# A change to a kernel

A Trainium2 kernel in raw Bass for eight cores. Each change is traced through the code before it is run; then its result is given, and at the end why.

## The inputs

From the reference program:

~~~python
kernel_name = 'mk_decoder_preln_d1_seqx_r4_9e0da5'
~~~

The reference program's inputs, by name, type and shape, before any split over the cores:

~~~text
x: float32 [32, 128, 256]
ctx_1024: float32 [32, 128, 256]
L0_attn_time_decay: float32 [256]
L0_attn_time_first: float32 [256]
L0_attn_time_mix_k: float32 [1, 1, 256]
L0_attn_time_mix_v: float32 [1, 1, 256]
L0_attn_time_mix_r: float32 [1, 1, 256]
L0_attn_W_key: float32 [256, 256]
L0_attn_W_value: float32 [256, 256]
L0_attn_W_receptance: float32 [256, 256]
L0_attn_W_output: float32 [256, 256]
L0_xattn_Wi: float32 [256, 256]
L0_xattn_bi: float32 [256]
L0_xattn_Wg: float32 [256, 256]
L0_xattn_bg: float32 [256]
L0_xattn_A: float32 [256, 256]
L0_xattn_Bm: float32 [256, 256]
L0_xattn_Wo: float32 [256, 256]
L0_xattn_bo: float32 [256]
L0_xattn_decay: float32 [1, 16, 1]
L0_ffn_w_gate: float32 [1024, 256]
L0_ffn_w_up: float32 [1024, 256]
L0_ffn_w_down: float32 [256, 1024]
~~~

## The kernel

This version passes the check below. Parts that the changes do not touch are left out, as marked.

~~~python
from collections import namedtuple
from contextlib import ExitStack
import concourse.bass as bass
from concourse import mybir
F32 = mybir.dt.float32
F16 = mybir.dt.float16
BF16 = mybir.dt.bfloat16
ALU = mybir.AluOpType
ACT = mybir.ActivationFunctionType
AX = mybir.AxisListType
CORES = 8
BATCH, T, D = 32, 128, 256
B = BATCH // CORES
INNER = 1024
P = 128
H = D // P
# ... lines 17 to 21 left out
LN_EPS = 1e-5
# ... lines 23 to 31 left out
TOKMAX = SMAX * B
Chunk = namedtuple("Chunk", "c p steps n first end seg set")
def make_chunks():
    out, t, seen = [], 0, {}
    for c, s in enumerate(STEPS):
        k = seen.get(s, 0)
        seen[s] = k + 1
        out.append(Chunk(c, c % 2, s, s * B, t, t + s, s + 1, (s, k % 2)))
        t += s
    return out
CHUNKS = make_chunks()
FIRST, SECOND, LAST = CHUNKS[0], CHUNKS[1], CHUNKS[-1]
SETS = sorted({s.set for s in CHUNKS})
# ... lines 45 to 58 left out
RING_STEPS = sorted([fill_step(j) for j in range(RING_READY, GROUPS)] + [keep_step(j) for j in range(GROUPS)]
                    + [s.end for s in CHUNKS[:-1]])
def ring_done(g):
    return 1 + RING_READY + sum(at <= g for at in RING_STEPS)
COLS = ["decay_rate", "first", "mix_k", "mix_v", "mix_r", "bi", "bg", "retain"]
def wait(eng, sem, value):
    if value > 0:
        eng.wait_ge(sem, value)
def run(step, start, pre, post, late, once, end):
    for piece, *part in start:
        piece(*part)
    for g in range(T):
        if step is not None:
            step(CHUNKS[[s.end > g for s in CHUNKS].index(True)], g)
# ... lines 73 to 75 left out
        for s in CHUNKS[:-1]:
            for at, piece, *part in (late if s.c == NCH - 2 else post):
                if s.end + at == g:
                    piece(s, *part)
        for s in CHUNKS[1:]:
# ... lines 81 to 83 left out
    for piece, *part in end:
# ... lines 85 to 93 left out
def decoder_layer(nc, x_d, ctx_d, cols_d, wk_d, wv_d, wr_d, wo_d, wi_d, wg_d, a_d, bm_d, wx_d,
                  bo_d, gate_d, up_d, down_d, out_d):
    with ExitStack() as ctx:
        def sb(name, shape, dt=F32):
            return ctx.enter_context(nc.sbuf_tensor(name, shape, dt))
        def sem(name):
            return ctx.enter_context(nc.semaphore(name))
        def sems(*names):
            return [sem(n) for n in names]
# ... lines 103 to 107 left out
        ps_a = bank("ps_a")
        ps_x = bank("ps_x")
        ps_f = bank("ps_f")
        ps_gu = pair(bank, "ps_gu")
        ps_ring = bank("ps_ring")
        cols = sb("cols", [P, len(COLS), H])
        wk, wv, wr, wo, wi, wg, wx = (sb(n, [P, H, D]) for n in ("wk", "wv", "wr", "wo", "wi", "wg", "wx"))
        w_now, w_before = ([sb(f"{n}{i}", [P, H, D]) for i in range(3)] for n in ("w_now", "w_before"))
        unmix = sb("unmix", [P, 3, H])
# ... lines 117 to 127 left out
        nhalf, eps = sb("nhalf", [P, 1]), sb("eps", [P, 1])
        magic, magic16, nmagic16 = (sb(n, [P, 1]) for n in ("magic", "magic16", "nmagic16"))
        wdec, nfirst, bgh = sb("wdec", [P, H]), sb("nfirst", [P, H]), sb("bgh", [P, H])
        def seg_tile(name, s):
            return sb(f"{name}_{s[0]}_{s[1]}", [P, H, B, s[0] + 1])
        def step_tile(name, s):
            return sb(f"{name}_{s[0]}_{s[1]}", [P, H, B, s[0]])
        dec_seg = {n: sb(f"dec_seg{n}", [P, H, B, n + 1]) for n in sorted(set(STEPS))}
        kseg, vseg, oseg, aseg, bseg, bvseg, pseg, qseg = (
            {s: seg_tile(n, s) for s in SETS}
            for n in ("kseg", "vseg", "oseg", "aseg", "bseg", "bvseg", "pseg", "qseg"))
        taur1 = step_tile("taur1", FIRST.set)
        dif = [{s: step_tile(f"dif{i}", s) for s in SETS} for i in range(3)]
        taur, ratio, fp, fq, den, rec, num, numg = (
            {s: step_tile(n, s) for s in SETS} for n in ("taur", "ratio", "fp", "fq", "den", "rec", "num", "numg"))
        cin = sb("cin", [P, H, B, T])
        ret_dec = {n: sb(f"ret_dec{n}", [P, H, B, n + 1]) for n in sorted(set(STEPS))}
        cseg, rseg = ({s: seg_tile(n, s) for s in SETS} for n in ("cseg", "rseg"))
        xin = sb("xin", [P, NCH, D])
        x2bo = sb("x2bo", [P, NCH, D])
        xn1, x2, xn2, x3, xc3, ot = (pair(sb, n, [P, D]) for n in ("xn1", "x2", "xn2", "x3", "xc3", "ot"))
# ... lines 149 to 154 stand in the diff
        xqm, xqT = pair(sb, "xqm", [P, D], F16), pair(sb, "xqT", [P, H, P], BF16)
        am3, amc, ramc, qs, sgh, hsc = (pair(sb, n, [P, 1]) for n in ("am3", "amc", "ramc", "qs", "sgh", "hsc"))
        th = pair(sb, "th", [P, UW])
        eg = pair(sb, "eg", [P, UW])
        idle = sb("idle", [P, 1])
        eg_last = sb("eg_last", [P, UNITS, UW])
        hid, hqm = sb("hid", [P, INNER]), sb("hqm", [P, INNER], F16)
        amh, amax, rmax, qh = (sb(n, [P, w]) for n, w in (("amh", UNITS), ("amax", 1), ("rmax", 1), ("qh", 1)))
# ... lines 163 to 165 left out
        ld_small, ld_ctx, ld_bo = sems("ld_small", "ld_ctx", "ld_bo")
        stored = [sem(f"stored{c}") for c in range(NCH)]
        ld_w = {n: sem(f"ld_{n}") for n in ("wk", "wv", "wr", "wo", "wi", "wg", "a", "bm", "wx")}
        ld_ffn = sems("ld_gate", "ld_up", "ld_down")
        zeroed, s_const, s_ident16, s_exp_w, s_cols, s_wdec, s_seg = sems(
            "zeroed", "s_const", "s_ident16", "s_exp_w", "s_cols", "s_wdec", "s_seg")
        s_warm, s_retdec = sem("s_warm"), sem("s_retdec")
        s_sgh, s_hsc, s_dq = sems("s_sgh", "s_hsc", "s_dq")
        s_ab, s_prep, s_ahi, s_alo = sems("s_ab", "s_prep", "s_ahi", "s_alo")
        s_wsum, s_wtot, s_wmean, s_wscale, s_wround, s_wclip, s_wq = sems(
            "s_wsum", "s_wtot", "s_wmean", "s_wscale", "s_wround", "s_wclip", "s_wq")
# ... lines 177 to 182 stand in the diff
        s_dif = sems("s_dif_decay", "s_dif_key", "s_dif_bonus")
        s_kvr = sems("s_k", "s_v", "s_r")
        s_o, s_exp, s_q, s_p, s_bv, carried_o = sems("s_o", "s_exp", "s_q", "s_p", "s_bv", "carried_o")
        carried_q, carried_p, carried_r = sems("carried_q", "carried_p", "carried_r")
        s_fq, s_den, s_rec, s_fp, s_num, s_numg, s_y = sems("s_fq", "s_den", "s_rec", "s_fp", "s_num", "s_numg", "s_y")
        pe_att, s_x2, s_x2bo, pe_xn2T = sems("pe_att", "s_x2", "s_x2bo", "pe_xn2T")
        s_csq, s_retr, s_ret, pe_inp, s_inp, pe_gate, s_tau, s_ginp = sems(
            "s_csq", "s_retr", "s_ret", "pe_inp", "s_inp", "pe_gate", "s_tau", "s_ginp")
        s_hi, s_lo, pe_rec, s_state = sems("s_hi", "s_lo", "pe_rec", "s_state")
        s_ring = sem("s_ring")
        s_taur1, s_silu = sems("s_taur1", "s_silu")
        pe_wx, s_x3, s_am3, s_amc, s_ramc, s_qs, s_xqm, pe_xqT, s_xqT = sems(
            "pe_wx", "s_x3", "s_am3", "s_amc", "s_ramc", "s_qs", "s_xqm", "pe_xqT", "s_xqT")
        pe_gu, s_th, s_eg, s_h, s_amh, s_amax, s_hmax, s_rmax, s_qh = sems(
            "pe_gu", "s_th", "s_eg", "s_h", "s_amh", "s_amax", "s_hmax", "s_rmax", "s_qh")
        pe_hqT, pe_dn, s_out = sems("pe_hqT", "pe_dn", "s_out")
# ... lines 199 to 201 left out
        def hb(t):
            return t.rearrange("p h b t -> p (h b) t")
        def flat(t):
            return t[:].rearrange("p h b t -> p (h b t)")
        def by_tb(t):
            return t.rearrange("p h b t -> p h t b")
        def tokens(t, s):
            return t[:, :, 0:s.n].rearrange("p h (t b) -> p h t b", b=B)
        def halves(ps, s):
            return ps[:, 0:H * s.n].rearrange("p (h n) -> p h n", h=H)
        def kvr_bank(s, i):
            return (ps_a, ps_f, ps_gu[0])[i] if s.c == 0 else ps_a
        def triples(first, n):
            a = first % RING * B * H * 3
            return ps_ring[:, a:a + n * B * H * 3].rearrange("p (b h i) -> p b h i", h=H, i=3)
        def spare_bank(g):
            return ps_rec[1 - CHUNKS[[s.end > g for s in CHUNKS].index(True)].p]
        def hidden_bank(s, u):
            return (*ps_gu, ps_a, ps_x)[u] if s is LAST else ps_gu[u % 2]
        def as_hbt(ps, s):
            return ps[:, 0:H * s.n].rearrange("p (h t b) -> p h b t", h=H, t=s.steps)
        def recs(chunks):
            return (len(REC_PARTS) - 1) * (chunks - 1) + 1 if chunks else 0
        def difference(eng, s, m):
            wait(eng, s_o, s.c + 1)
            before, now = hb(oseg[s.set][:, :, :, 0:s.steps]), hb(oseg[s.set][:, :, :, 1:s.seg])
            k = hb(kseg[s.set][:, :, :, 1:s.seg])
            a, b = ((before, now), (k, now), (before, k))[m]
            eng.tensor_tensor(hb(dif[m][s.set][:]), a, b, ALU.subtract).then_inc(s_dif[m], 1)
        def numerator(eng, s):
# ... lines 232 to 237 stand in the diff
            eng.tensor_tensor(tokens(yT[s.p], s), by_tb(numg[s.set][:]), by_tb(rec[s.set][:]),
                               ALU.mult).then_inc(s_y, 1)
        def normalise(eng, s, k, src, dst):
            n = s.n
            wait(eng, s_rs[k], s.c + 1)
            eng.tensor_scalar(dst, src, mv[k][s.p][0:n, 0:1], rs[k][s.p][0:n, 0:1], ALU.subtract, ALU.mult)\
                .then_inc(s_xn[k], 1)
        def norm1(eng, s):
            normalise(eng, s, 0, xin[0:s.n, s.c, :], xn1[s.p][0:s.n])
        def norm2(eng, s):
            normalise(eng, s, 1, x2[s.p][0:s.n], xn2[s.p][0:s.n])
        def gated_inp(eng, s):
            wait(eng, s_tau, s.c + 1)
            w = slice(0, s.n)
            eng.tensor_tensor(ginp[s.p][:, :, w], tau[s.p][:, :, w], inp[s.p][:, :, w], ALU.mult).then_inc(s_ginp, 1)
        def centre3(eng, s):
            wait(eng, s_mv[2], s.c + 1)
            eng.tensor_scalar(xc3[s.p][0:s.n], x3[s.p][0:s.n], mv[2][s.p][0:s.n, 0:1], None, ALU.subtract)\
                .then_inc(s_xn[2], 1)
        block = ctx.enter_context(nc.Block())
        @block.sync
        def _(sp):
            def load_x(s):
                sp.dma_start(xin[0:s.n, s.c, :], x_d[s.first * B:s.end * B]).then_inc(ld_x[s.c], 16)
            def weight(name, t, src):
# ... lines 263 to 272 stand in the diff
            weight("bm", ab, bm_d)
            sp.dma_start(bo[:], bo_d).then_inc(ld_bo, 16)
            weight("wi", wi, wi_d)
            weight("wg", wg, wg_d)
            for m, src in enumerate((gate_d, up_d, down_d)):
                sp.dma_start(w_in[:, m, :], src).then_inc(ld_ffn[m], 16)
            weight("wx", wx, wx_d)
            for s in CHUNKS[2:]:
                load_x(s)
            for s in CHUNKS:
                sp.wait_ge(s_out, s.c + 1)
                sp.dma_start(out_d[s.first * B:s.end * B], ot[s.p][0:s.n, :]).then_inc(stored[s.c], 16)
            for s in CHUNKS:
                sp.wait_ge(stored[s.c], 16)
        @block.gpsimd
        def _(pool):
            pool.memset(ident[:], 0.0).then_inc(zeroed, 1)
            pool.memset(nhalf[:], -0.5)
            pool.memset(eps[:], LN_EPS)
# ... lines 292 to 294 left out
            pool.memset(xnT[:, :, 0:B], 0.0)
            first = CHUNKS[0].set
            pool.memset(kseg[first][:, :, :, 0:1], NEG)
            pool.memset(bseg[first][:, :, :, 0:1], 0.0)
            pool.memset(bvseg[first][:, :, :, 0:1], 0.0)
# ... lines 300 to 304 left out
            pool.wait_ge(zeroed, 1)
            pool.affine_select(out=ident[:], in_=ident[:], compare_op=ALU.not_equal, fill=1.0, base=0,
                               pattern=[[-1, P]], channel_multiplier=1).then_inc(s_const, 1)
            pool.wait_ge(s_const, 1)
            pool.tensor_scalar(ident16[:], ident[:], 1.0, 0.0, ALU.mult, ALU.add).then_inc(s_ident16, 1)
            def on_pool(piece):
                return lambda s, *part: piece(pool, s, *part)
            def denominator(s):
# ... lines 313 to 323 stand in the diff
                    pool.wait_ge(s_wscale, 1)
                wait(pool, s_amc, s.c + 1)
                pool.tensor_scalar(sgh[p][0:n], amc[p][0:n], w_127[0:n, 0:1], 2.0 if s is LAST else 1.0, ALU.mult,
                                   ALU.mult).then_inc(s_sgh, 1)
                wait(pool, s_sgh, s.c + 1)
                pool.tensor_scalar(hsc[p][0:n], amc[p][0:n], w_127[0:n, 1:2],
                                   1.0 if s is LAST else sgh[p][0:n, 0:1], ALU.mult, ALU.mult).then_inc(s_hsc, 1)
            def down_scale(s):
# ... lines 332 to 336 left out
            def mix_weights_r(now):
                if now:
                    pool.wait_ge(ld_small, 16)
                    pool.wait_ge(ld_w["wr"], 16)
                else:
                    pool.wait_ge(s_unmix, 1)
                dst, done = (w_now[2], s_w_now[2]) if now else (w_before[2], s_w_before[2])
                for h in range(H):
                    share = cols[:, 4, h:h + 1] if now else unmix[:, 2, h:h + 1]
                    last = pool.tensor_scalar(dst[:, h], wr[:, h], share, 0.0, ALU.mult, ALU.add)
                last.then_inc(done, 1)
            def carry(s, t_from, t_to, ready, done):
                if s.c + 1 == NCH:
                    return
                wait(pool, ready, s.c + 1)
                pool.tensor_copy(hb(t_to[CHUNKS[s.c + 1].set][:, :, :, 0:1]),
                                 hb(t_from[s.set][:, :, :, s.steps:s.seg])).then_inc(done, 1)
# ... lines 354 to 361 stand in the diff
                pool.tensor_tensor(hb(numg[s.set][:]), hb(taur1[:]), hb(num[s.set][:]), ALU.mult).then_inc(s_numg, 1)
            def residual_bias(s):
                if s.c == 0:
                    pool.wait_ge(ld_bo, 16)
                wait(pool, s_x2, s.c + 1)
                pool.tensor_tensor(x2bo[0:s.n, s.c], x2[s.p][0:s.n], bo[0:s.n], ALU.add).then_inc(s_x2bo, 1)
            def ternary(m, j):
                pool.wait_ge(s_wclip, WPIECES * m + j + 1)
                w = slice(j * WP, (j + 1) * WP)
# ... lines 371 to 377 stand in the diff
            ], pre=[
                (-49, rstd, 0), (-30, on_pool(difference), 0), (-29, on_pool(difference), 1),
                (-28, on_pool(difference), 2), (-25, weigh), (-25, denominator), (-21, on_pool(numerator)),
                (-18, on_pool(quotient)), (-13, rstd, 1), (-5, carry, pseg, bvseg, s_p, carried_p), (-4, residual_bias),
                (-3, carry, qseg, bseg, s_q, carried_q), (-3, carry, oseg, kseg, s_o, carried_o),
                (-3, carry, rseg, cseg, s_retr, carried_r),
                (-3, on_pool(gated_inp)),
            ], post=[(5, on_pool(centre3)), (6, rstd, 2), (9, gate_scales), (32, down_scale)],
                late=[(5, on_pool(centre3)), (6, rstd, 2), (9, gate_scales), (26, down_scale)],
                once=[(4, residual_bias, FIRST)]
                + weight_pieces(ternary, TERNARY_AT),
# ... lines 389 to 394 stand in the diff
            def step(s, g):
                k = g - s.first
                wait(act, pe_rec, g + 1)
                if g == 0 or g in RING_STEPS:
                    act.wait_ge(s_ring, ring_done(g))
                if g == T - 1:
                    state = states[s.p][:, :, k * B:(k + 1) * B]
                else:
                    state = triples(g + 1, 1)[:, :, :, 2].rearrange("p b h -> p h b")
                act.activation(state, halves(ps_rec[s.p], s)[:, :, k * B:(k + 1) * B], ACT.Tanh,
                               scale=1.0 / PRE_SCALE).then_inc(s_state, 1)
            def mix_weights_now(i):
                act.wait_ge(ld_w[("wk", "wv")[i]], 16)
                for h in range(H):
                    last = act.activation(w_now[i][:, h], (wk, wv)[i][:, h], ACT.Copy, scale=cols[:, 2 + i, h:h + 1])
                last.then_inc(s_w_now[i], 1)
            def denominator(s):
                wait(act, s_fq, s.c + 1)
                act.activation(den[s.set][:], fq[s.set][:], ACT.Copy, scale=2.0, bias=2.0).then_inc(s_den, 1)
            def square_ctx(s):
                if s.c == 0:
                    act.wait_ge(ld_ctx, 16)
                act.activation(hb(cseg[s.set][:, :, :, 1:s.seg]), hb(cin[:, :, :, s.first:s.end]), ACT.Square)\
# ... lines 418 to 423 stand in the diff
                wait(act, pe_kvr[0], s.c + 1)
                act.activation(kseg[s.set][:, :, :, 1:s.seg], as_hbt(kvr_bank(s, 0), s), ACT.Copy).then_inc(s_kvr[0], 1)
            def evac_v(s):
                wait(act, pe_kvr[1], s.c + 1)
                act.activation(vseg[s.set][:, :, :, 1:s.seg], as_hbt(kvr_bank(s, 1), s), ACT.Copy).then_inc(s_kvr[1], 1)
            def evac_r(s):
                wait(act, pe_kvr[2], s.c + 1)
                act.activation(taur[s.set][:], as_hbt(kvr_bank(s, 2), s), ACT.Tanh, scale=0.5).then_inc(s_kvr[2], 1)
            def one_more(s):
                wait(act, s_kvr[2], s.c + 1)
                act.activation(taur1[:], taur[s.set][:], ACT.Copy, bias=1.0).then_inc(s_taur1, 1)
            def exp_decay(s):
# ... lines 436 to 438 left out
                for h in range(H):
                    last = act.activation(aseg[s.set][:, h, :, 1:s.seg], dif[0][s.set][:, h], ACT.Exp,
                                          bias=wdec[:, h:h + 1])
                last.then_inc(s_exp, 1)
            def exp_key(s):
                wait(act, s_dif[1], s.c + 1)
                act.activation(hb(bseg[s.set][:, :, :, 1:s.seg]), hb(dif[1][s.set][:]), ACT.Exp).then_inc(s_exp, 1)
            def exp_bonus(s):
                wait(act, s_dif[2], s.c + 1)
                for h in range(H):
                    last = act.activation(ratio[s.set][:, h], dif[2][s.set][:, h], ACT.Exp, bias=nfirst[:, h:h + 1])
                last.then_inc(s_exp, 1)
            def evac_inp(s):
                wait(act, pe_inp, s.c + 1)
                for h in range(H):
                    last = act.activation(inp[s.p][:, h, 0:s.n], halves(ps_x, s)[:, h], ACT.Identity,
                                          bias=cols[:, 5, h:h + 1])
                last.then_inc(s_inp, 1)
            def evac_gate(s):
                wait(act, pe_gate, s.c + 1)
                for h in range(H):
                    last = act.activation(tau[s.p][:, h, 0:s.n], halves(ps_x, s)[:, h], ACT.Tanh,
# ... lines 461 to 477 left out
            def evac_xq(s):
                wait(act, pe_xqT, s.c + 1)
                act.activation(xqT[s.p][:, :, 0:s.n], halves(ps_f, s), ACT.Identity, bias=nmagic16[:, 0:1])\
# ... lines 481 to 494 left out
            def take_silu_table():
                act.activation(idle[:], nhalf[:], ACT.Silu)
# ... lines 497 to 500 left out
                act.activation(hqm[0:s.n, w], hid[0:s.n, w], ACT.Identity, scale=qh[0:s.n, 0:1],
                               bias=magic16[0:s.n, 0:1]).then_inc(s_hq[q], 1)
            def evac_hq(s, q):
                k = NK // HALVES
                wait(act, pe_hqT, HALVES * s.c + q + 1)
                wait(act, pe_dn, s.c)
                act.activation(hqT[:, k * q:k * (q + 1), 0:s.n],
# ... lines 508 to 515 stand in the diff
            ], pre=[
                (-47, evac_norm), (-33, evac_k), (-20, square_ctx), (-29, exp_decay), (-28, exp_key), (-27, exp_bonus), (-26, evac_v),
                (-21, evac_r), (-7, evac_inp), (-4, evac_gate),
            ], post=[
                (9, quantise_x), (11, evac_xq), (14, silu_tanh, 0), (15, silu_tanh, 1), (19, silu_tanh, 2),
                (26, silu_tanh, 3),
                (32, quantise_h, 0), (33, quantise_h, 1), (34, evac_hq, 0), (39, evac_hq, 1),
            ], late=[
                (9, quantise_x), (11, evac_xq), (14, silu_tanh, 0), (15, silu_tanh, 1), (19, silu_tanh, 2),
                (20, silu_tanh, 3), (26, quantise_h, 0), (27, quantise_h, 1), (28, evac_hq, 0), (29, evac_hq, 1),
            ], once=weight_pieces(weight_sum, SUM_AT, SUM_SCALAR) + weight_pieces(round_weights, ROUND_AT), end=[
# ... lines 527 to 529 left out
        def _(dve):
# ... lines 531 to 540 left out
            def step(s, g):
# ... lines 542 to 545 left out
                dve.scalar_tensor_tensor(out=gs_hi[q][:, :, :, 2],
                                         in0=tau[s.p][:, :, k * B:(k + 1) * B].rearrange("p h b -> p b h"), scalar=1.0,
                                         in1=triples(g, 1)[:, :, :, 2], op0=ALU.add, op1=ALU.mult).then_inc(s_hi, 1)
# ... lines 549 to 553 left out
            def fill(j):
                g = GROUP * j
                s = CHUNKS[[s.end > g for s in CHUNKS].index(True)]
                k = (g - s.first) * B
# ... lines 558 to 560 left out
                dve.tensor_scalar(triples(g, GROUP)[:, :, :, 1].rearrange("p b h -> p h b"),
                                  tau[s.p][:, :, k:k + GROUP * B], 1.0, None, ALU.add).then_inc(s_ring, 1)
            def keep(first, last):
                s = CHUNKS[[s.end >= first for s in CHUNKS].index(True)]
                n = last - first + 1
                k = (first - 1 - s.first) * B
                dve.tensor_copy(states[s.p][:, :, k:k + n * B],
                                triples(first, n)[:, :, :, 2].rearrange("p b h -> p h b")).then_inc(s_ring, 1)
            def keep_group(j):
                g = GROUP * j
                keep(g + (g in [0] + [s.end for s in CHUNKS]), g + GROUP - 1)
            def constants():
# ... lines 573 to 575 left out
                dve.tensor_scalar(nfirst[:], cols[:, 1, :], -1.0, None, ALU.mult)
                dve.tensor_scalar(bgh[:], cols[:, 6, :], 0.5, None, ALU.mult)
                dve.tensor_scalar(wdec[:], wdec[:], -1.0, None, ALU.mult).then_inc(s_wdec, 1)
                dve.wait_ge(s_wdec, 1)
                for n in dec_seg:
                    for h in range(H):
                        dve.tensor_scalar(dec_seg[n][:, h, :, 1:], dec_seg[n][:, h, :, 1:], wdec[:, h:h + 1], None,
                                          ALU.add)
                    last = dve.memset(dec_seg[n][:, :, :, 0:1], NEG)
                last.then_inc(s_seg, 1)
            def retention_decay():
                dve.wait_ge(s_retdec, len(ret_dec))
                for n in ret_dec:
                    for h in range(H):
                        last = dve.tensor_scalar(ret_dec[n][:, h, :, 1:], ret_dec[n][:, h, :, 1:], cols[:, 7, h:h + 1],
                                                 None, ALU.add)
                last.then_inc(s_seg, 1)
            def retention(s):
# ... lines 594 to 597 left out
                dve.tensor_tensor_scan(flat(rseg[s.set]), flat(ret_dec[s.steps]), flat(cseg[s.set]), 0.0,
                                       ALU.mult, ALU.add).then_inc(s_retr, 1)
            def recurrence_weights(part):
                if part == 0:
                    dve.wait_ge(ld_w["a"], 16)
                    dve.wait_ge(ld_w["bm"], 16)
                    dve.scalar_tensor_tensor(out=ab[:], in0=a32[:], scalar=0.5, in1=ab[:], op0=ALU.mult, op1=ALU.add)\
# ... lines 605 to 616 left out
            def weight_sum(m, j):
                dve.wait_ge(ld_ffn[m], 16)
                dve.tensor_reduce(w_sum[:, m, j:j + 1], w_in[:, m, j * WP:(j + 1) * WP], AX.X, ALU.add,
                                  apply_absolute_value=True).then_inc(s_wsum_vector, 1)
            def weight_totals(m0, m1):
                dve.wait_ge(s_wsum, len([m for m, _ in SUM_START + SUM_SCALAR if m < m1]))
                dve.wait_ge(s_wsum_vector, len([m for m, _ in SUM_VECTOR if m < m1]))
                dve.tensor_reduce(w_tot[:, m0:m1], w_sum[:, m0:m1, :], AX.X, ALU.add).then_inc(s_wpart, 1)
            def weight_scales(m0, m1):
                k = 1 if m0 == 0 else 2
                dve.wait_ge(s_wtot, k)
                dve.tensor_scalar(w_mean[:, m0:m1], ps_gu[0][:, m0:m1], 1.0 / (INNER * D), Q_MIN, ALU.mult, ALU.max)\
# ... lines 629 to 638 left out
            def stats(s, k, src):
                n = s.n
                dve.bn_stats(st[k][s.p][0:n], src).then_inc(s_st[k], 1)
                wait(dve, s_st[k], s.c + 1)
                dve.bn_aggr(mv[k][s.p][0:n], st[k][s.p][0:n]).then_inc(s_mv[k], 1)
            def on_dve(piece):
                return lambda s: piece(dve, s)
            def stats1(s):
                wait(dve, ld_x[s.c], 16)
                stats(s, 0, xin[0:s.n, s.c, :])
# ... lines 649 to 654 stand in the diff
                for h in range(H):
                    last = dve.tensor_scalar(w_before[i][:, h], (wk, wv)[i][:, h], unmix[:, i, h:h + 1], None, ALU.mult)
                last.then_inc(s_w_before[i], 1)
            def scan_max(s):
                if s.c == 0:
                    dve.wait_ge(s_seg, 3)
                wait(dve, s_kvr[0], s.c + 1)
                wait(dve, carried_o, s.c)
                dve.tensor_tensor_scan(flat(oseg[s.set]), flat(dec_seg[s.steps]), flat(kseg[s.set]), 0.0,
                                       ALU.add, ALU.max).then_inc(s_o, 1)
            def scan_q(s):
                wait(dve, s_exp, 3 * s.c + 2)
                wait(dve, carried_q, s.c)
                dve.tensor_tensor_scan(flat(qseg[s.set]), flat(aseg[s.set]), flat(bseg[s.set]), 0.0,
                                       ALU.mult, ALU.add).then_inc(s_q, 1)
            def scan_p(s):
                wait(dve, s_bv, s.c + 1)
                wait(dve, carried_p, s.c)
                dve.tensor_tensor_scan(flat(pseg[s.set]), flat(aseg[s.set]), flat(bvseg[s.set]), 0.0,
                                       ALU.mult, ALU.add).then_inc(s_p, 1)
            def bonus_q(s):
                wait(dve, s_exp, 3 * s.c + 3)
                wait(dve, s_q, s.c + 1)
                dve.scalar_tensor_tensor(out=hb(fq[s.set][:]), in0=hb(ratio[s.set][:]), scalar=RATIO_MAX,
                                         in1=hb(qseg[s.set][:, :, :, 0:s.steps]), op0=ALU.min, op1=ALU.mult)\
                    .then_inc(s_fq, 1)
            def bonus_p(s):
                wait(dve, s_p, s.c + 1)
                dve.scalar_tensor_tensor(out=hb(fp[s.set][:]), in0=hb(ratio[s.set][:]), scalar=RATIO_MAX,
                                         in1=hb(pseg[s.set][:, :, :, 0:s.steps]), op0=ALU.min, op1=ALU.mult)\
                    .then_inc(s_fp, 1)
            def reciprocal(s, j):
                wait(dve, s_den, s.c + 1)
                a, b = REC_PARTS[j:j + 2] if s.c else (REC_PARTS[0], REC_PARTS[-1])
                w = slice(*(H * B * s.steps * i // REC_PARTS[-1] for i in (a, b)))
                dve.reciprocal(flat(rec[s.set])[:, w], flat(den[s.set])[:, w])\
                    .then_inc(s_rec, 1)
            def gate_y(s):
                wait(dve, s_kvr[2], s.c + 1)
                wait(dve, s_num, s.c + 1)
                dve.scalar_tensor_tensor(out=hb(numg[s.set][:]), in0=hb(taur[s.set][:]), scalar=1.0,
                                         in1=hb(num[s.set][:]), op0=ALU.add, op1=ALU.mult).then_inc(s_numg, 1)
            def residual1(s):
                wait(dve, pe_att, s.c + 1)
                wait(dve, s_x2bo, s.c - 1)
                dve.tensor_tensor(x2[s.p][0:s.n], xin[0:s.n, s.c, :], ps_x[0:s.n, 0:D], ALU.add).then_inc(s_x2, 1)
# ... lines 701 to 703 left out
            def retained(s):
                wait(dve, pe_xn2T, s.c + 1)
                wait(dve, s_retr, s.c + 1)
                dve.tensor_tensor(tokens(ret[s.p], s),
                                  ps_x[:, 0:H * s.n].rearrange("p (h t b) -> p h t b", h=H, b=B),
                                  by_tb(rseg[s.set][:, :, :, 1:s.seg]), ALU.mult).then_inc(s_ret, 1)
            def residual2(s):
                wait(dve, pe_wx, s.c + 1)
                wait(dve, s_x2bo, s.c + 1)
                dve.tensor_tensor(x3[s.p][0:s.n], ps_f[0:s.n, 0:D], x2bo[0:s.n, s.c], ALU.add).then_inc(s_x3, 1)
# ... lines 714 to 720 left out
            def scales3(s):
                n, p = s.n, s.p
                wait(dve, s_am3, s.c + 1)
                wait(dve, s_rs[2], s.c + 1)
                dve.tensor_scalar(amc[p][0:n], am3[p][0:n], rs[2][p][0:n, 0:1], Q_MIN, ALU.mult, ALU.max)\
# ... lines 726 to 729 left out
                dve.scalar_tensor_tensor(out=qs[p][0:n], in0=ramc[p][0:n], scalar=127.0, in1=rs[2][p][0:n],
                                         op0=ALU.mult, op1=ALU.mult).then_inc(s_qs, 1)
            def quantise_x(s):
                wait(dve, s_qs, s.c + 1)
                dve.tensor_scalar(xqm[s.p][0:s.n], xc3[s.p][0:s.n], qs[s.p][0:s.n, 0:1], MAGIC16, ALU.mult, ALU.add)\
                    .then_inc(s_xqm, 1)
            def gate_silu(s, u):
                wait(dve, s_th, UNITS * s.c + u + 1)
                wait(dve, s_h, UNITS * s.c + u - 1)
                dve.scalar_tensor_tensor(out=eg[u % 2][0:s.n], in0=th[u % 2][0:s.n], scalar=1.0,
                                         in1=hidden_bank(s, u)[0:s.n, 0:UW], op0=ALU.add, op1=ALU.mult)\
# ... lines 741 to 771 left out
            def residual3(s):
# ... lines 773 to 776 left out
                dve.scalar_tensor_tensor(out=ot[s.p][0:s.n], in0=ps_x[0:s.n, 0:D], scalar=dq[s.p][0:s.n, 0:1],
                                         in1=x3[s.p][0:s.n], op0=ALU.mult, op1=ALU.add).then_inc(s_out, 1)
            def quantise_h1(s):
# ... lines 780 to 782 left out
                w = slice(q * INNER // HALVES, (q + 1) * INNER // HALVES)
                dve.tensor_scalar(hqm[0:s.n, w], hid[0:s.n, w], qh[0:s.n, 0:1], MAGIC16, ALU.mult, ALU.add)\
                    .then_inc(s_hq[q], 1)
            def evac_hq1(s):
                q, k = HALVES - 1, NK // HALVES
                wait(dve, pe_hqT, HALVES * (s.c + 1))
                wait(dve, pe_dn, s.c)
                dve.tensor_scalar(hqT[:, k * q:k * (q + 1), 0:s.n],
# ... lines 791 to 800 stand in the diff
                (fill, 0),
            ], pre=[
                (-50, stats1), (-48, on_dve(norm1)), (-31, scan_max), (-26, scan_q), (-25, bonus_q), (-23, scan_p),
                (-23, reciprocal, 0), (-22, bonus_p), (-22, reciprocal, 1), (-21, reciprocal, 2),
                (-20, reciprocal, 3), (-19, gate_y), (-17, retention),
                (-15, residual1), (-14, stats2), (-12, on_dve(norm2)), (-10, retained),
            ], post=[
                (2, residual2), (3, stats3), (7, absmax3), (8, scales3),
# ... lines 809 to 816 left out
            ], once=[
# ... lines 818 to 821 left out
                + [(s.end, keep, s.end, s.end) for s in CHUNKS[:-1]]
                + weight_pieces(weight_sum, SUM_AT_VECTOR, SUM_VECTOR) + weight_pieces(clip_weights, CLIP_AT), end=[
# ... lines 824 to 829 left out
        def _(pe):
            pe.wait_ge(s_warm, 1)
            def keep_warm(n, spare=ps_rec[1], add=False):
                for a in range(0, n, WARM_N):
                    w = min(WARM_N, n - a)
                    pe.matmul(spare[:, 0:w], warm[:, 0:P], warm[:, 0:w], start=not add, stop=True,
                              skip_group_check=add)
            pe.wait_ge(s_ident16, 1)
            def step(s, g):
# ... lines 839 to 841 left out
                def out(m):
                    return ps_rec[s.p][:, m * s.n + k * B:m * s.n + (k + 1) * B]
# ... lines 844 to 846 left out
                for m in range(H):
                    for k2 in range(H):
                        for w in (a_hi, a_lo):
                            pe.matmul(out(m), w[:, k2, m * P:(m + 1) * P], gs_hi[q][:, :, k2, 2], start=False,
                                      stop=False, skip_group_check=True)
                wait(pe, s_lo, g)
                for m in range(H):
                    for k2 in range(H):
                        last = pe.matmul(out(m), a_hi[:, k2, m * P:(m + 1) * P], gs_lo[q][:, :, k2, 2], start=False,
                                         stop=(k2 == H - 1), skip_group_check=True)
# ... lines 857 to 860 left out
                                        ident[0:s.n, 0:s.n])
                return last
            def project(dst, w, src, s, m):
                for k in range(H):
                    last = pe.matmul(halves(dst, s)[:, m], w[:, k, m * P:(m + 1) * P], src[:, k, 0:s.n],
                                     start=(k == 0), stop=(k == H - 1))
                return last
            def project_tokens(dst, w, src, s, k):
                return pe.matmul(dst[0:s.n, 0:D], src[:, k, 0:s.n], w[:, k, :], start=(k == 0), stop=(k == H - 1))
            def norm1_T(s):
# ... lines 871 to 879 stand in the diff
                w = (w_before if before else w_now)[i]
                a = s.first * B + (0 if before else B)
                for k in range(H):
                    last = pe.matmul(kvr_bank(s, i)[:, m * s.n:(m + 1) * s.n], w[:, k, m * P:(m + 1) * P],
                                     xnT[:, k, a:a + s.n], start=(not before and k == 0), stop=(before and k == H - 1))
                if m == H - 1 and before:
                    last.then_inc(pe_kvr[i], 1)
            def att_out(s, k):
                if k == 0:
                    if s.c == 0:
                        pe.wait_ge(ld_w["wo"], 16)
# ... lines 891 to 894 left out
                last = project_tokens(ps_x, wo, yT[s.p], s, k)
                if k == H - 1:
                    last.then_inc(pe_att, 1)
            def norm2_T(s):
                wait(pe, s_xn[1], s.c + 1)
                transposes(ps_x, xn2[s.p], s).then_inc(pe_xn2T, 1)
            def inp_mm(s, m):
                if m == 0:
                    if s.c == 0:
                        pe.wait_ge(ld_w["wi"], 16)
                    wait(pe, s_ret, s.c + 1)
                last = project(ps_x, wi, ret[s.p], s, m)
                if m == H - 1:
                    last.then_inc(pe_inp, 1)
            def gate_mm(s, m):
                if m == 0:
                    if s.c == 0:
                        pe.wait_ge(ld_w["wg"], 16)
                    wait(pe, s_inp, s.c + 1)
                last = project(ps_x, wg, inp[s.p], s, m)
                if m == H - 1:
                    last.then_inc(pe_gate, 1)
            def preactivation(s, gated, m):
                if m == 0:
# ... lines 919 to 922 left out
                    else:
                        wait(pe, s_state, CHUNKS[s.c - 1].first)
                w, src = ((ab, inp), (an, ginp))[gated]
                for k in range(H):
                    last = pe.matmul(halves(ps_rec[s.p], s)[:, m], w[:, k, m * P:(m + 1) * P], src[s.p][:, k, 0:s.n],
                                     start=(not gated and m == 0 and k == 0), stop=False, skip_group_check=True)
                if s is FIRST and gated and m == H - 1:
                    last.then_inc(pe_rec, 1)
            def state_out(s, k):
                if k == 0:
                    if s.c == 0:
                        pe.wait_ge(ld_w["wx"], 16)
                    if s is LAST:
                        pe.wait_ge(s_state, T)
                    pe.wait_ge(s_ring, ring_done(s.end))
                    wait(pe, s_xqT, s.c)
                last = project_tokens(ps_f, wx, states[s.p], s, k)
                if k == H - 1:
                    last.then_inc(pe_wx, 1)
            def weight_total(m0, m1):
                pe.wait_ge(s_wpart, 1 if m0 == 0 else 2)
                pe.matmul(ps_gu[0][:, m0:m1], ones[:], w_tot[:, m0:m1], start=True, stop=True).then_inc(s_wtot, 1)
            def xq_T(s):
                wait(pe, s_xqm, s.c + 1)
                for h in range(H):
                    last = pe.matmul(ps_f[:, h * s.n:(h + 1) * s.n], xqm[s.p][0:s.n, h * P:(h + 1) * P],
                                     ident16[0:s.n, 0:s.n], start=True, stop=True)
                last.then_inc(pe_xqT, 1)
            def gate_up(s, u):
# ... lines 952 to 958 left out
                elif s is not LAST:
# ... lines 960 to 966 left out
            def hidden_T(s, q):
                wait(pe, s_hq[q], s.c + 1)
                for k in range(NK // HALVES):
                    c = q * NK // HALVES + k
                    last = pe.matmul(ps_gu[q][:, k * s.n:(k + 1) * s.n], hqm[0:s.n, c * P:(c + 1) * P],
                                     ident16[0:s.n, 0:s.n], start=True, stop=True)
                last.then_inc(pe_hqT, 1)
            def down(s, q):
                if q == 0:
# ... lines 976 to 978 left out
                    if s is LAST:
                        wait(pe, s_h, UNITS * NCH)
                wait(pe, s_hqT[q], s.c + 1)
                for k in range(q * NK // HALVES, (q + 1) * NK // HALVES):
                    last = pe.matmul(ps_x[0:s.n, 0:D], hqT[:, k, 0:s.n], w_q[:, 2, k * D:(k + 1) * D],
# ... lines 984 to 1005 left out
            def all_kvr(s, i):
                return [(kvr, s, i, m, before) for m in range(H) for before in (False, True)]
# ... lines 1008 to 1011 left out
            placed = [(s.first + at, columns[piece]) for s in CHUNKS[1:] for at, piece, *_ in pre]
            placed += [(s.end + at, columns[piece]) for s in CHUNKS[:-1]
                       for at, piece, *_ in (late if s.c == NCH - 2 else post)]
            weight_sums = [(14, weight_total, 0, 2), (17, weight_total, 2, 3)]
            placed += [(at, columns[piece]) for at, piece, *_ in weight_sums]
            once = list(weight_sums)
            for g in range(T):
                missing = BUSY - sum(n for at, n in placed if at == g)
                if missing > 0:
# ... lines 1021 to 1027 stand in the diff
                (inp_mm, FIRST, 1), (keep_warm, WARM_N), (gate_mm, FIRST, 0), (gate_mm, FIRST, 1),
                (preactivation, FIRST, 0, 0), (preactivation, FIRST, 0, 1),
                (preactivation, FIRST, 1, 0), (preactivation, FIRST, 1, 1),
            ], pre=pre, post=post, late=late, once=once, end=[
                (state_out, LAST, 0), (state_out, LAST, 1), (keep_warm, 12 * WARM_N, ps_rec[0]), (xq_T, LAST),
                (keep_warm, 2 * WARM_N, ps_rec[0]), (gate_up, LAST, 0), (gate_up, LAST, 1), (gate_up, LAST, 2), (gate_up, LAST, 3),
                (keep_warm, 19 * WARM_N, ps_rec[0]), (hidden_T, LAST, 0), (hidden_T, LAST, 1), (keep_warm, 2 * WARM_N, ps_rec[0]),
                (down, LAST, 0), (down, LAST, 1)])
def kernel(**inputs):
# ... lines 1037 to 1045 left out
    cols = [get[a_ + "time_decay"], get[a_ + "time_first"], get[a_ + "time_mix_k"], get[a_ + "time_mix_v"],
            get[a_ + "time_mix_r"], get[x_ + "bi"], get[x_ + "bg"],
            np.repeat(get[x_ + "decay"].reshape(-1), D // get[x_ + "decay"].size)]
    shared = {
        "cols": np.stack([half_cols(c.reshape(-1)) for c in cols], axis=1),
        "wk": by_rows(get[a_ + "W_key"]), "wv": by_rows(get[a_ + "W_value"]),
# ... lines 1052 to 1060 left out
    for core in range(CORES):
        mine = slice(core * B, (core + 1) * B)
        feeds.append({
            "in_x": np.ascontiguousarray(get["x"][mine].transpose(1, 0, 2).reshape(T * B, D)),
            "in_ctx": np.ascontiguousarray(get["ctx_1024"][mine].reshape(B, T, H, P).transpose(3, 2, 0, 1)),
            **shared})
    nc = bacc.Bacc("TRN2", target_bir_lowering=False, num_devices=CORES)
    names = ["x", "ctx", "cols", "wk", "wv", "wr", "wo", "wi", "wg", "a", "bm", "wx", "bo", "gate", "up", "down"]
    args = [nc.dram_tensor(f"in_{n}", feeds[0][f"in_{n}"].shape, F32, kind="ExternalInput").ap() for n in names]
    out = nc.dram_tensor("out", (T * B, D), F32, kind="ExternalOutput").ap()
    decoder_layer(nc, *args, out)
    r = run_bass_kernel_spmd(nc, feeds, core_ids=list(range(CORES)))
    y = [r.results[c]["out"].reshape(T, B, D).transpose(1, 0, 2) for c in range(CORES)]
    return np.concatenate(y, axis=0)
~~~

## The check

Each version is built for the chip and then run in the instruction-level simulator with its race detector on. The run must end, and the outputs must be finite and agree with the reference within bounds. A version can fail by a data race, a semaphore race, a deadlock, NaN or inf, wrong values, a read of memory that it has not written, or a refusal by the build. The simulator fills memory that was never written with NaN and refuses most reads of bytes that still belong to an earlier tile.

## Change 1, to the kernel above

~~~diff
--- before.py
+++ after.py
@@ -149,6 +149,7 @@
         st, mv, ve, rs = ([pair(sb, f"{n}{k}", [P, w]) for k in range(3)]
                           for n, w in (("st", 6), ("mv", 2), ("ve", 1), ("rs", 1)))
         xnT = sb("xnT", [P, H, B + T * B])
+        xk_now, xkT = (sb(n, [P, H, FIRST.n]) for n in ("xk_now", "xkT"))
         yT, ret, inp, tau, ginp = (pair(sb, n, [P, H, TOKMAX]) for n in ("yT", "ret", "inp", "tau", "ginp"))
         states = pair(sb, "states", [P, H, TOKMAX])
         gs_hi, gs_lo = pair(sb, "gs_hi", [P, B, H, 3], F16), pair(sb, "gs_lo", [P, B, H, 3], F16)
@@ -177,6 +178,7 @@
         s_wpart, s_wsum_vector = sems("s_wpart", "s_wsum_vector")
         s_st, s_mv, s_ve, s_rs, s_xn = ([sem(f"{n}{k}") for k in range(3)]
                                         for n in ("s_st", "s_mv", "s_ve", "s_rs", "s_xn"))
+        s_xk_now, s_xkT, s_xnT_half = sems("s_xk_now", "s_xkT", "s_xnT_half")
         pe_xnT, s_xnT, s_unmix = sems("pe_xnT", "s_xnT", "s_unmix")
         s_w_now, s_w_before = ([sem(f"{n}_{i}") for i in "kvr"] for n in ("s_w_now", "s_w_before"))
         pe_kvr = sems("pe_k", "pe_v", "pe_r")
@@ -232,6 +234,9 @@
             wait(eng, s_fp, s.c + 1)
             eng.tensor_tensor(hb(num[s.set][:]), hb(fp[s.set][:]), hb(vseg[s.set][:, :, :, 1:s.seg]),
                                ALU.add).then_inc(s_num, 1)
+        def weighted(eng, s):
+            eng.tensor_tensor(hb(bvseg[s.set][:, :, :, 1:s.seg]), hb(bseg[s.set][:, :, :, 1:s.seg]),
+                              hb(vseg[s.set][:, :, :, 1:s.seg]), ALU.mult).then_inc(s_bv, 1)
         def quotient(eng, s):
             wait(eng, s_numg, s.c + 1)
             wait(eng, s_rec, recs(s.c + 1))
@@ -263,10 +268,9 @@
                 sp.dma_start(t[:], src).then_inc(ld_w[name], 16)
             load_x(CHUNKS[0])
             sp.dma_start(cols[:], cols_d).then_inc(ld_small, 16)
-            weight("wk", wk, wk_d)
             weight("wv", wv, wv_d)
+            load_x(CHUNKS[1])
             weight("wr", wr, wr_d)
-            load_x(CHUNKS[1])
             sp.dma_start(cin[:], ctx_d).then_inc(ld_ctx, 16)
             weight("wo", wo, wo_d)
             weight("a", a32, a_d)
@@ -313,11 +317,10 @@
                 wait(pool, s_fq, s.c + 1)
                 pool.tensor_scalar(hb(den[s.set][:]), hb(fq[s.set][:]), 2.0, 2.0, ALU.mult, ALU.add).then_inc(s_den, 1)
             def rstd(s, k):
-                n = s.n
                 wait(pool, s_mv[k], s.c + 1)
-                pool.tensor_tensor(ve[k][s.p][0:n], mv[k][s.p][0:n, 1:2], eps[0:n], ALU.add).then_inc(s_ve[k], 1)
-                wait(pool, s_ve[k], s.c + 1)
-                pool.tensor_tensor(rs[k][s.p][0:n], ve[k][s.p][0:n], nhalf[0:n], ALU.pow).then_inc(s_rs[k], 1)
+                pool.scalar_tensor_tensor(out=rs[k][s.p][0:s.n], in0=mv[k][s.p][0:s.n, 1:2], scalar=LN_EPS,
+                                          in1=nhalf[0:s.n], op0=ALU.add, op1=ALU.pow)\
+                    .then_inc(s_rs[k], 1)
             def gate_scales(s):
                 n, p = s.n, s.p
                 if s.c == 0:
@@ -354,8 +357,7 @@
             def weigh(s):
                 wait(pool, s_exp, 3 * s.c + 2)
                 wait(pool, s_kvr[1], s.c + 1)
-                pool.tensor_tensor(hb(bvseg[s.set][:, :, :, 1:s.seg]), hb(bseg[s.set][:, :, :, 1:s.seg]),
-                                   hb(vseg[s.set][:, :, :, 1:s.seg]), ALU.mult).then_inc(s_bv, 1)
+                weighted(pool, s)
             def gate_y(s):
                 wait(pool, s_taur1, s.c + 1)
                 wait(pool, s_num, s.c + 1)
@@ -371,7 +373,7 @@
                 pool.tensor_scalar(w_q[:, m, w], w_in[:, m, w], -MAGIC, 1.0, ALU.add, ALU.mult).then_inc(s_wq, 1)
             run(None, start=[
                 (rstd, FIRST, 0), (mix_weights_r, True), (mix_weights_r, False), (rstd, SECOND, 0),
-                (weigh, FIRST), (numerator, pool, FIRST), (gate_y, FIRST),
+                (numerator, pool, FIRST), (gate_y, FIRST),
                 (carry, FIRST, oseg, kseg, s_o, carried_o), (carry, FIRST, qseg, bseg, s_q, carried_q),
                 (carry, FIRST, pseg, bvseg, s_p, carried_p), (rstd, FIRST, 1),
                 (carry, FIRST, rseg, cseg, s_retr, carried_r),
@@ -389,6 +391,7 @@
                 end=[(rstd, LAST, 2), (gate_scales, LAST), (down_scale, LAST)])
         @block.scalar
         def _(act):
+            act.dma_start(wk[:], wk_d).then_inc(ld_w["wk"], 16)
             act.wait_ge(ld_small, 16)
             act.activation(wdec[:], cols[:, 0, :], ACT.Exp).then_inc(s_exp_w, 1)
             act.wait_ge(s_ident16, 1)
@@ -418,6 +421,10 @@
                     .then_inc(s_csq, 1)
             def evac_norm(s):
                 wait(act, pe_xnT, s.c + 1)
+                if s is FIRST:
+                    act.activation(xnT[:, 0, B:B + s.end * B], halves(ps_a, s)[:, 0], ACT.Copy).then_inc(s_xnT_half, 1)
+                    act.activation(xnT[:, 1, B:B + s.end * B], halves(ps_a, s)[:, 1], ACT.Copy).then_inc(s_xnT, 1)
+                    return
                 act.activation(xnT[:, :, B + s.first * B:B + s.end * B], halves(ps_a, s), ACT.Copy)\
                     .then_inc(s_xnT, 1)
             def evac_k(s):
@@ -508,8 +515,8 @@
                                ps_gu[q][:, 0:k * s.n].rearrange("p (k n) -> p k n", k=k),
                                ACT.Identity, bias=nmagic16[:, 0:1]).then_inc(s_hqT[q], 1)
             run(step, start=[
-                (mix_weights_now, 0), (evac_norm, FIRST), (mix_weights_now, 1), (evac_k, FIRST),
-                (exp_decay, FIRST), (evac_v, FIRST), (exp_key, FIRST), (exp_bonus, FIRST), (denominator, FIRST),
+                (evac_norm, FIRST), (mix_weights_now, 1), (mix_weights_now, 0), (evac_k, FIRST),
+                (exp_decay, FIRST), (exp_key, FIRST), (exp_bonus, FIRST), (evac_v, FIRST), (denominator, FIRST),
                 (evac_norm, SECOND), (evac_r, FIRST), (one_more, FIRST), (square_ctx, FIRST),
             ] + [(weight_sum, *mj) for mj in SUM_START] + [
                 (evac_k, SECOND), (evac_inp, FIRST), (evac_gate, FIRST),
@@ -649,6 +656,22 @@
             def unmixed():
                 dve.wait_ge(ld_small, 16)
                 dve.tensor_scalar(unmix[:], cols[:, 2:5, :], -1.0, 1.0, ALU.mult, ALU.add).then_inc(s_unmix, 1)
+            def keys_now(s):
+                wait(dve, pe_xnT, s.c + 1)
+                for h in range(H):
+                    last = dve.tensor_scalar(xk_now[:, h], halves(ps_a, s)[:, h], cols[:, 2, h:h + 1], None, ALU.mult)
+                last.then_inc(s_xk_now, 1)
+            def mix_keys(s):
+                dve.wait_ge(s_unmix, 1)
+                dve.wait_ge(s_xk_now, 1)
+                for h in range(H):
+                    dve.wait_ge((s_xnT_half, s_xnT)[h], 1)
+                    dve.scalar_tensor_tensor(out=xkT[:, h], in0=xnT[:, h, 0:s.n], scalar=unmix[:, 0, h:h + 1],
+                                             in1=xk_now[:, h], op0=ALU.mult, op1=ALU.add).then_inc(s_xkT, 1)
+            def weigh(s):
+                wait(dve, s_exp, 3 * s.c + 2)
+                wait(dve, s_kvr[1], s.c + 1)
+                weighted(dve, s)
             def mix_weights_before(i):
                 dve.wait_ge(s_unmix, 1)
                 dve.wait_ge(ld_w[("wk", "wv")[i]], 16)
@@ -791,10 +814,12 @@
                                   ps_gu[q][:, 0:k * s.n].rearrange("p (k n) -> p k n", k=k), -MAGIC16, None, ALU.add)\
                     .then_inc(s_hqT[q], 1)
             run(step, start=[
-                (stats1, FIRST), (unmixed,), (norm1, dve, FIRST), (mix_weights_before, 0), (constants,),
-                (mix_weights_before, 1), (retention_decay,), (stats1, SECOND), (scan_max, FIRST),
+                (stats1, FIRST), (unmixed,), (norm1, dve, FIRST), (constants,),
+                (keys_now, FIRST), (mix_keys, FIRST), (mix_weights_before, 1), (mix_weights_before, 0),
+                (retention_decay,), (stats1, SECOND), (scan_max, FIRST),
                 (difference, dve, FIRST, 0), (difference, dve, FIRST, 1), (difference, dve, FIRST, 2),
-                (norm1, dve, SECOND), (scan_q, FIRST), (bonus_q, FIRST), (scan_p, FIRST), (bonus_p, FIRST),
+                (norm1, dve, SECOND), (scan_q, FIRST), (bonus_q, FIRST), (weigh, FIRST), (scan_p, FIRST),
+                (bonus_p, FIRST),
                 (reciprocal, FIRST, 0), (quotient, dve, FIRST), (retention, FIRST), (residual1, FIRST),
                 (stats2, FIRST), (norm2, dve, FIRST), (retained, FIRST), (recurrence_weights, 0),
                 (recurrence_weights, 1), (recurrence_weights, 2), (recurrence_weights, 3), (gated_inp, dve, FIRST),
@@ -871,9 +896,18 @@
                 wait(pe, s_xn[0], s.c + 1)
                 wait(pe, *((s_kvr[0], 1) if s is SECOND else (s_kvr[2], s.c)))
                 transposes(ps_a, xn1[s.p], s).then_inc(pe_xnT, 1)
+            def mixed_keys(s, k):
+                if k == 0:
+                    pe.wait_ge(ld_w["wk"], 16)
+                wait(pe, s_xkT, k + 1)
+                for m in range(H):
+                    last = pe.matmul(halves(kvr_bank(s, 0), s)[:, m], wk[:, k, m * P:(m + 1) * P], xkT[:, k],
+                                     start=(k == 0 and m == 0), stop=(k == H - 1), skip_group_check=True)
+                if k == H - 1:
+                    last.then_inc(pe_kvr[0], 1)
             def kvr(s, i, m, before):
                 if m == 0 and not before:
-                    if s.c == 0:
+                    if s.c == (i == 0):
                         pe.wait_ge(s_w_now[i], 1)
                         pe.wait_ge(s_w_before[i], 1)
                     wait(pe, *((s_xnT, s.c + 1), (s_kvr[0], s.c + 1), (s_kvr[1], s.c + 1))[i if s.c else 0])
@@ -1021,7 +1055,7 @@
                     once.append((g, keep_warm, missing, spare_bank(g),
                                  any(s.first - 5 <= g < s.first for s in CHUNKS[1:])))
             run(step, start=[(norm1_T, FIRST)]
-                + all_kvr(FIRST, 0) + all_kvr(FIRST, 1) + all_kvr(FIRST, 2)
+                + [(mixed_keys, FIRST, 0), (mixed_keys, FIRST, 1)] + all_kvr(FIRST, 1) + all_kvr(FIRST, 2)
                 + [(norm1_T, SECOND), (keep_warm, 2 * WARM_N)] + all_kvr(SECOND, 0)
                 + [(keep_warm, 4 * WARM_N), (att_out, FIRST, 0), (att_out, FIRST, 1),
                 (keep_warm, 6 * WARM_N), (norm2_T, FIRST), (keep_warm, 2 * WARM_N), (inp_mm, FIRST, 0),
~~~

### Trace

**Step 1. Hunks in order.**
- SBUF: adds `xk_now` and `xkT`, each `[P, H, FIRST.n]` fp32.
- Semaphores: adds `s_xk_now`, `s_xkT`, `s_xnT_half`.
- `weighted(eng, s)`: the product into `bvseg`, incrementing `s_bv`, now shared.
- Sync queue: drops the `wk` load and issues `load_x(CHUNKS[1])` before `wr`.
- Pool `rstd`: one `scalar_tensor_tensor` replaces an add and a pow, so `ve` and `s_ve` leave it.
- Pool `weigh` calls `weighted`; the Pool start list loses `(weigh, FIRST)`.
- ACT: issues the `wk` DMA first. `evac_norm(FIRST)` becomes two activations out of `ps_a`, incrementing `s_xnT_half` and then `s_xnT`. The start list is reordered.
- DVE: adds `keys_now` (reads `ps_a`), `mix_keys` (writes `xkT`) and `weigh`; its start list is reordered.
- PE: adds `mixed_keys`, writing `kvr_bank(s, 0)`. The weight wait in `kvr` becomes `s.c == (i == 0)`. The start list uses `mixed_keys` for FIRST.

**Step 2. Loads and weight waits.** Does `ld_w["wk"]` still have one source? The sync `weight("wk", ...)` is removed and `act.dma_start(wk[:], wk_d).then_inc(ld_w["wk"], 16)` replaces it, so it reaches 16 once. Its printed users, `mix_weights_now(0)`, `mix_weights_before(0)` and `mixed_keys` at `k == 0`, all wait for 16. `ld_x` is one semaphore per chunk, so moving SECOND's load mixes no counts.

For `kvr`, FIRST has `s.c` 0: i = 1 and 2 give `0 == False`, so they wait. SECOND has `s.c` 1: i = 0 gives `1 == True`, so it waits for `s_w_now[0]` and `s_w_before[0]`. That is the first use of those weights, since FIRST's keys now use `wk` itself. Covered.

**Step 3. `rstd`.** The operands are `mv[...][0:s.n, 1:2]` and `nhalf[0:s.n]`, both SBUF, with an immediate scalar: (var + 1e-5) pow -0.5, the same formula. No PSUM operand reaches Pool. The Trainium skill does not say whether this particular form is accepted on Pool, so a small doubt remains. The intermediate `ve` is gone, and with it the need for its wait. `s_ve` has no printed waiter left.

**Step 4. `weigh` on DVE.** For FIRST it waits `s_exp >= 2` and `s_kvr[1] >= 1`. ACT's order is exp_decay, exp_key, exp_bonus, evac_v. exp_bonus needs `s_dif[2]`, which DVE's third `difference` raises earlier in the DVE list. evac_v needs `pe_kvr[1]`, from PE's `all_kvr(FIRST, 1)`. PE needs `s_w_before[1]`, which DVE raises before `scan_max`. No cycle appears.

`scan_p(FIRST)` waits `s_bv >= 1`. Can Pool's `weigh(SECOND)` supply that count? It needs `s_exp >= 5`, and SECOND's exponentials follow its differences, which need `s_o >= 2` from a DVE scan issued after the start list. So it cannot come early.

Column 0 of `bvseg` is a Pool memset that stands before Pool's `rstd`; DVE's `norm1` waits on `s_rs[0]`, raised later on that queue. Lines 300-304 are left out, so nothing further is claimed about that memset.

**Step 5. Arithmetic of the mixed keys.** `unmix` is 1 - mix and `cols[:, 2]` is mix_k. `xk_now[:, h]` = norm × mix and `xkT[:, h]` = previous norm × unmix + `xk_now`. `xnT[:, h, 0:s.n]` is shifted by B columns, which is the previous step. The product with `wk` equals the old pair of products.

In PSUM, k = 0, m = 0 has `start=True` and clears the bank's bits. k = 0, m = 1 overwrites its columns because the bits are clear. k = 1 adds to both. The accumulation is sound under the Trainium skill's PSUM page.

DVE reads after its own writes: `xk_now` is covered by `dve.wait_ge(s_xk_now, 1)`, whose increment is on the second instruction, and `unmix` by `s_unmix`.

**Step 6. Two readers of `ps_a`.** `evac_norm` on ACT waits `pe_xnT >= 1` and reads `halves(ps_a, s)[:, 0]`, then `[:, 1]`. `keys_now` on DVE waits `pe_xnT >= 1` and reads the same two halves. Is either held behind the other? DVE waits for `s_xnT_half` only later, in `mix_keys`; ACT waits for nothing from DVE. Both can run when the transposes finish. The Trainium skill's PSUM page counts ScalarE and VectorE reads of one bank and quadrant as a collision, reads against reads included. The printed lines leave this unordered.

**Step 7. Who may overwrite `ps_a`?** `kvr_bank(FIRST, 0)` is `ps_a`, the bank holding the transposed norm. For `mixed_keys(FIRST, 0)` PE waits `ld_w["wk"] >= 16` and `s_xkT >= 1`, then runs m = 0 and m = 1:
- m = 0 writes `halves(ps_a, s)[:, 0]`, columns 0 to n-1.
- m = 1 writes `halves(ps_a, s)[:, 1]`, columns n to 2n-1.

Which reads are finished at `s_xkT = 1`? That increment comes from `mix_keys` at h = 0. Before it, DVE waited `s_xk_now >= 1`, so both DVE reads are over. DVE also waited `s_xnT_half >= 1`, so ACT's first activation, over `[:, 0]`, is over. ACT's second activation, `xnT[:, 1, ...]` from `halves(ps_a, s)[:, 1]`, reports on `s_xnT`. DVE waits for that only at h = 1, before the second increment of `s_xkT`.

So at k = 0, m = 1, PE writes columns n to 2n-1 while ACT may still read them. Could another PE wait close it? PE's start order is `norm1_T(FIRST)`, `mixed_keys 0`, `mixed_keys 1`. `wait(pe, s_xkT, k + 1)` with 2 comes at k = 1, after both k = 0 matmuls. The `wk` wait is a DMA issued before any ACT compute, so it says nothing about `evac_norm`. `s_xnT` is first waited on by PE in `kvr(FIRST, 1)`, later still. Nothing closes it.

Even m = 0, in the other half, is a TensorE write into the bank that ACT is reading. In the version before, FIRST's `kvr` waited for the whole `s_xnT`, so this opening is new.

**Step 8. Remaining places.** `norm1_T(SECOND)` rewrites `ps_a` after `s_kvr[0] >= 1`, when evac_k has read the keys, so it is ordered. `xkT` and `xk_now` are written and used only for FIRST. Growth is two small tiles.

**Step 9. Weighing.** No deadlock and no wrong formula was found. The firm fault is in step 7: PE's k = 0, m = 1 write to the second half of `ps_a` has no ordering against ACT's second evacuation of those same bytes. The pair of reads in step 6 meets the same bank earlier and is also unordered. Both are data races on PSUM, and a race detector should report one of them. The build's acceptance of the Pool instruction is the only competing doubt.

Verdict before the run: it fails with a data race (chance of passing: 5 in 100).

### Result

The version was refused by the build.

~~~text
ValueError: I-106: Engine Pool is invalid for TensorScalarPtr instruction. Must be DVE. A scalar_tensor_tensor runs only on the Vector engine (DVE), and the compiler refuses the program. Use nc.vector.scalar_tensor_tensor
  line 291, in decoder_layer: @block.gpsimd
  line 374, in _: run(None, start=[
  line 69, in run: piece(*part)
  line 321, in rstd: pool.scalar_tensor_tensor(out=rs[k][s.p][0:s.n], in0=mv[k][s.p][0:s.n, 1:2], scalar=LN_EPS,
~~~

## Trying a fix

The message refuses `pool.scalar_tensor_tensor` in `rstd`, its line 321, reached from the Pool start list: it allows that instruction only on DVE. The change set it off by fusing the add of `LN_EPS` and the `pow`; step 3 had only doubted it. No other printed Pool piece issues that form. Pool needs two `tensor_tensor` instructions, `ve` between them and a wait on `s_ve`, a pair that this queue already ran; `eps` is still filled. Moving `rstd` to DVE would reorder two queues. The refusal also hides step 7's race: `s_xkT` at 1 covers `s_xnT_half`, not ACT's second read of `ps_a`, while `mixed_keys` writes both halves at `k == 0`. PE must wait for `s_xnT` at 1 there; the DVE work on half 0 stays early.

~~~diff
--- before.py
+++ after.py
@@ -319,7 +319,8 @@
             def rstd(s, k):
                 wait(pool, s_mv[k], s.c + 1)
-                pool.scalar_tensor_tensor(out=rs[k][s.p][0:s.n], in0=mv[k][s.p][0:s.n, 1:2], scalar=LN_EPS,
-                                          in1=nhalf[0:s.n], op0=ALU.add, op1=ALU.pow)\
-                    .then_inc(s_rs[k], 1)
+                n = s.n
+                pool.tensor_tensor(ve[k][s.p][0:n], mv[k][s.p][0:n, 1:2], eps[0:n], ALU.add).then_inc(s_ve[k], 1)
+                wait(pool, s_ve[k], s.c + 1)
+                pool.tensor_tensor(rs[k][s.p][0:n], ve[k][s.p][0:n], nhalf[0:n], ALU.pow).then_inc(s_rs[k], 1)
             def gate_scales(s):
                 n, p = s.n, s.p
@@ -900,4 +901,5 @@
                 if k == 0:
                     pe.wait_ge(ld_w["wk"], 16)
+                    pe.wait_ge(s_xnT, 1)
                 wait(pe, s_xkT, k + 1)
                 for m in range(H):
~~~

Pool again issues only forms that the build accepted before, with one `s_ve` count per chunk. The added PE wait cannot close a cycle: ACT raises `s_xnT` after `pe_xnT`, which `norm1_T(FIRST)` has already raised, and SECOND's increment needs PE's later transposes. Both ACT reads and both DVE reads then precede the first write. What remains is the unordered pair of reads of `ps_a`, should the check count reads, and left-out waits around the reordered starts. Chance of passing: 83 in 100.

The patched version failed with a data race.

~~~text
PsumBankConflict: PSUM bank conflict (core 0): Activation READ(ps_a) and the earlier DVE READ(ps_a) both use PSUM bank 2, partitions 0-31, and nothing orders them: the earlier instruction is DVE instruction #19 and engine Activation is only synchronized with DVE instructions through #11. Two engines may not access one 2048-byte PSUM bank within the same 32-partition quadrant at the same time, reads included and whether or not their bytes overlap (here partitions 0-127 on DVE and 0-127 on Activation): the bank is one single-ported RAM per partition and the hardware does not arbitrate. On trn2 the NEFF runs to completion and NRT reports TRAINIUM_NC_ERROR_TYPE_PSUM_COLLISION (NRT_EXEC_COMPLETED_WITH_ERR, code 1004), a colliding read can return corrupted data and a colliding Activation or DVE write is mostly dropped; measured for every pairing of a PE write, an Activation read or write and a DVE read or write in one block, clean across quadrants and across banks. Order the two with a semaphore wait, or put them on different banks. (neuron-cc's scheduler fences such pairs, in a pass conco
~~~

### A second try, on top of the first

The first fault is gone: the build accepts `rstd`. The first patch fell short on `ps_a`, leaving the pair of reads of step 6. In bank 2, DVE instruction #19, a read in `keys_now`, and ACT's read in `evac_norm(FIRST)` both wait only for `pe_xnT`. ACT is synchronized with DVE only through #11, likely `norm1` through PE. The message, cut at its end, counts reads against reads. `keys_now`, added by the change, set it off. One reader must leave the bank or wait. `xnT[:, h, B:B + s.n]` is the copy ACT makes of half `h`, so `keys_now` can read that after `s_xnT_half` or `s_xnT`. Waiting while still reading `ps_a` would need both evacuations finished; this source lets half 0 begin after the first.

~~~diff
--- before.py
+++ after.py
@@ -659,7 +659,7 @@
                 dve.tensor_scalar(unmix[:], cols[:, 2:5, :], -1.0, 1.0, ALU.mult, ALU.add).then_inc(s_unmix, 1)
             def keys_now(s):
-                wait(dve, pe_xnT, s.c + 1)
                 for h in range(H):
-                    last = dve.tensor_scalar(xk_now[:, h], halves(ps_a, s)[:, h], cols[:, 2, h:h + 1], None, ALU.mult)
+                    dve.wait_ge((s_xnT_half, s_xnT)[h], 1)
+                    last = dve.tensor_scalar(xk_now[:, h], xnT[:, h, B:B + s.n], cols[:, 2, h:h + 1], None, ALU.mult)
                 last.then_inc(s_xk_now, 1)
             def mix_keys(s):
~~~

DVE no longer touches `ps_a` here, so ACT alone reads the transposes and PE writes only after `s_xnT`. The copy holds the same fp32 values in the same `[P, n]` shape. No cycle appears: ACT's evacuation waits only for PE, and PE's transposes need `norm1`, which DVE ran earlier. SECOND's increment of `s_xnT` comes only after `pe_kvr[0]`, hence after these waits. A further fault in the reordered start lists, behind left-out lines, is the remaining risk. Chance of passing: 87 in 100.

The patched version passed the check.

The run confirms that both patches together pass; the patched version was not run on a chip. The patch cures the bank conflict, but DVE's mix of half 0 now waits, through `s_xk_now`, for `s_xnT`, so that overlap is given up. "Waiting while still reading `ps_a` would need both evacuations finished" holds only where `keys_now` is the one that waits: `keys_now` could keep its wait for `pe_xnT`, and ACT could wait for `s_xk_now` before its two reads. "likely `norm1` through PE" is a guess. PE's added wait is now redundant, and no run tested it alone.

## Why change 1 failed

The rule comes from the message: `scalar_tensor_tensor` belongs to DVE alone. Before the change Pool's `rstd` used two `tensor_tensor` calls; its arithmetic was right in both forms.

The second rule is that of the Trainium skill's PSUM page: two engines' reads of one bank and quadrant need an order, even for different bytes. Before the change, only ACT read FIRST's transposes in `ps_a`, and `kvr` waited for `s_xnT` before PE overwrote them.

On a chip. The build refuses this version, so no program exists and nothing reaches a chip.

The trace in hindsight. The verdict named the wrong failure for this version, and step 3 gave the deciding line too little weight: it left a small doubt, which step 9 ranked below the races. A refusal by the build comes before any race can be seen. The printed code gave a hint: every other `scalar_tensor_tensor` in it is on `dve`, and Pool's `gate_y` uses `one_more` and a plain `tensor_tensor` where DVE's `gate_y` fuses the add. That pattern suggests the rule but does not prove it.

With the refusal cured, step 6 proved right: the check reports the pair of reads and counts it as a data race. The opening of step 7 follows from the code, since `s_xnT_half` covers only the first of ACT's two reads. No run showed it, because the first try had already closed it with a wait. In the patched version `keys_now` reads `xnT`, and its waits would close that opening even without PE's.

To carry over. When a change fuses two Pool instructions into `scalar_tensor_tensor`, check first that Pool may run that instruction; the message here allows it only on DVE, and a build refusal is met before any race. When a second engine is to read a PSUM bank in a quadrant that another engine also reads, order the two reads, or let the second engine wait for the SBUF copy and read that.
